# A change to a kernel

A Trainium2 kernel in raw Bass. Each change is traced through the code before it is run; then its result is given, and at the end why.

## The inputs

From the reference program:

~~~python
kernel_name = 'mk_prb_d1_jaxref_r4_a3a1dd'
~~~

The reference program's inputs, by name, type and shape:

~~~text
L0_attn_x: float32 [2, 2048, 256]
L0_attn_Wqk_t: float32 [256, 256]
L0_attn_Wv_t: float32 [256, 256]
L0_attn_Wo_t: float32 [256, 256]
L0_attn_tau_t: float32 [16, 1, 1]
L0_attn_Wqk_c: float32 [256, 256]
L0_attn_Wv_c: float32 [256, 256]
L0_attn_Wo_c: float32 [256, 256]
L0_attn_tau_c: float32 [8, 1, 1]
L0_attn_ln1_w: float32 [256]
L0_attn_ln1_b: float32 [256]
L0_attn_ln2_w: float32 [256]
L0_attn_ln2_b: float32 [256]
L0_attn_gamma1: float32 [256]
L0_attn_gamma2: float32 [256]
L0_ffn_router_W: float32 [256, 8]
L0_ffn_router_b: float32 [8]
L0_ffn_W1: float32 [8, 256, 1024]
L0_ffn_b1: float32 [8, 1024]
L0_ffn_W2: float32 [8, 1024, 256]
L0_ffn_b2: float32 [8, 256]
~~~

## The kernel

This version passes the check below. Parts that the changes do not touch are left out, as marked.

~~~python
from contextlib import ExitStack
import numpy as np
import concourse.bass as bass
from concourse import mybir
F32 = mybir.dt.float32
F32R = mybir.dt.float32r
I32 = mybir.dt.int32
U32 = mybir.dt.uint32
ALU = mybir.AluOpType
ACT = mybir.ActivationFunctionType
AX = mybir.AxisListType
P = 128
EPS = 1e-5
def at_least(eng, sem, value):
    if isinstance(value, int) and value <= 0:
        return
    eng.wait_ge(sem, value)
def apart(eng):
    eng.nop(nofuse=True)
def build(nc, x, Wqk_t, Wv_t, Wo_t, tau_t, Wqk_c, Wv_c, Wo_c, tau_c, ln1_w, ln1_b, ln2_w, ln2_b,
          gamma1, gamma2, router_W, router_b, W1, b1, W2, b2, out):
    NB, S, D = x.shape
    H = tau_t.shape[0]
    CH = tau_c.shape[0]
    DH = D // H
    CD = D // CH
    NE, _, F = W1.shape
    KC = D // P
    FC = F // P
    TOK = NB * S
    TILES = TOK // P
    TB = S // P
    GT = 4
    GROUPS = TILES // GT
    GN = GT * P
    GB = GROUPS // NB
    HC = P // DH
    SLOT_TILES = (TOK - NE) // P + NE
# ... lines 39 to 51 left out
    with ExitStack() as ctx:
        def sb(name, shape, dt=F32):
            return ctx.enter_context(nc.sbuf_tensor(name, shape, dt))
        def sem(name):
            return ctx.enter_context(nc.semaphore(name))
        ps = ctx.enter_context(nc.psum_tensor("ps", [P, 8, 512], F32))
        XNW = sb("XNW", [P, 3 * 2 * KC * F])
        XN = XNW[:, 0:TILES * D].rearrange("p (t d) -> p t d", t=TILES)
        XN_REST = XNW[:, TILES * D:]
        shared = sb("shared", [P, TILES * D])
        Vflat = sb("V", [P, NB * TB * D])
        V = Vflat[:, :].rearrange("p (b m h d) -> p b m h d", b=NB, m=TB, h=H)
        V_rows = Vflat[:, :].rearrange("p (b t n) -> p b t n", b=NB, t=TB)
        AT = Vflat[:, :].rearrange("p (b c n) -> p b c n", b=NB, c=KC)
        YG = shared[:, :].rearrange("p (t d) -> p t d", t=TILES)
        ident = sb("ident", [P, P])
        early = sb("early", [P, 3 * KC * D])
        wo = sb("wo", [P, KC, D])
        wqkc = sb("wqkc", [P, KC, D])
        woc = sb("woc", [P, KC, D])
# ... lines 72 to 79 stand in the diff
        tauc = sb("tauc", [P, KC])
        ones = sb("ones", [P, P])
        blockones = sb("blockones", [P, P])
        diag = sb("diag", [P, CD])
        gate = sb("gate", [P, TILES])
        pos_u = sb("pos_u", [P, TILES], U32)
        emap = sb("emap", [1, SLOT_TILES], I32)
        nhalf = sb("nhalf", [P, 2, GT])
        mv1 = sb("mv1", [P, 2, GT, 2])
        st1 = sb("st1", [P, 2, GT, 6])
        vv = sb("vv", [P, 2, 2, GT])
        ve1 = vv[:, :, 0]
        rs1 = sb("rs1", [P, 2, GT])
        rs_all = sb("rs_all", [P, 2, TILES])
        nmr = sb("nmr", [P, 2, GT])
# ... lines 95 to 102 left out
        def views(area):
            at = [0]
            def take(shape, dt=F32):
                n = int(np.prod(shape))
                words = n if dt == F32 else n // 2
                v = area[:, at[0]:at[0] + words]
                at[0] += words
                assert at[0] <= area.shape[1], at[0]
                if dt != F32:
                    v = v.bitcast(dt)
                if len(shape) > 1:
                    names = "abcdef"[:len(shape)]
                    v = v.rearrange("p (" + " ".join(names) + ") -> p " + " ".join(names),
                                    **{k: s for k, s in zip(names, shape)})
                return v
            return take
        DEEP = 4
        probs = views(shared[:, :])([DEEP, S])
        take = views(shared[:, :])
# ... lines 122 to 127 left out
        take = views(early[:, :])
# ... lines 129 to 131 left out
        take = views(early[:, :])
        xs = take([3, D])
        b2s = take([3, D])
        take = views(work[:, :])
# ... lines 136 to 175 left out
        late_loaded = sem("late_loaded")
# ... lines 177 to 226 left out
        HALF = P // 2
        AUX = 3 * DH
        ROWS = AUX + 4
# ... lines 230 to 233 left out
        def fill_stack(sp, i, hh):
            r0 = i * 2 * DH + hh * DH
            w = w_parts[:, bass.ds(i * 2 + hh, 1), :].rearrange("c h n -> (c h) n")
            for r in range(2):
                at = r * HALF
                for k, part in enumerate((0, 0, 1)):
                    sp.dma_start(stat_raw[at + k * DH:at + (k + 1) * DH, hh], q_parts[part, bass.ds(r0, DH), :]
                                 ).then_inc(stack_loaded[hh], 16)
                for k, part in enumerate((0, 1, 0)):
                    sp.dma_start(mov_raw[at + k * DH:at + (k + 1) * DH, hh].rearrange("d (k n) -> d k n", k=2),
                                 q_parts[part, bass.ds(r0, DH), :].rearrange("d (k r n) -> d r k n", r=2, k=2)[:, r]
                                 ).then_inc(stack_loaded[hh], 16)
                sp.dma_start(stat_raw[at + AUX + 2:at + AUX + 4, hh], w).then_inc(stack_loaded[hh], 16)
                sp.dma_start(mov_raw[at + AUX:at + AUX + 2, hh].rearrange("d (k n) -> d k n", k=2),
                             w.rearrange("d (k r n) -> d r k n", r=2, k=2)[:, r]).then_inc(stack_loaded[hh], 16)
        def fill_v(i, hh):
            head = 2 * i + hh
            nc.gpsimd.tensor_tensor(Vh[:, hh, :, 0:DH], V[:, bass.ds(head // H, 1), :, bass.ds(head % H, 1)]
                                    .rearrange("p b m h d -> p (b h m) d"),
# ... lines 253 to 259 stand in the diff
                def load_x(G, par):
                    at_least(sp, xn_ready, G - 1)
                    at_least(sp, z_ready, G - 1)
                    sp.dma_start(xg[:, par], xt[:, bass.ds(G * GT, GT), :]).then_inc(xload[par], 16)
                def keep(G, par):
                    sp.wait_ge(xn_ready, G + 1)
                    sp.dma_start(XN[:, bass.ds(G * GT, GT), :], xng[:, par]).then_inc(xn_kept[par], 16)
                    sp.dma_start(xn_rows[:, bass.ds(G * GT, GT), :], xng[:, par]).then_inc(xn_kept[par], 16)
                def store_q(G, par):
                    b, tok = G // GB, (G % GB) * GN
                    sp.wait_ge(q_split, G + 1)
                    for part in range(2):
                        sp.dma_start(q_parts[part, bass.ds(b * D, D), bass.ds(tok, GN)]
# ... lines 273 to 281 left out
                def const(dst, src):
                    sp.dma_start(dst, src).then_inc(const_loaded, 16)
# ... lines 284 to 324 left out
            def _(pool):
# ... lines 326 to 373 left out
                pool.wait_ge(v_taken, 2 * GB)
# ... lines 375 to 377 left out
            def _(dve):
                def stats_x(G, par):
# ... lines 380 to 393 left out
                    nc.vector.tensor_scalar(vv[:, par, 1], mv1[:, par, :, 1], 1.0 + EPS, EPS * EPS,
                                            ALU.mult, ALU.add).then_inc(var1_ready, 1)
# ... lines 396 to 406 left out
                def back(G, par):
                    dve.wait_ge(q_taken, 2 * G + 2)
                    at_least(dve, q_stored[par], 2 * 16 * (G // 2))
                    nc.vector.scalar_tensor_tensor(qr, qf, SPLIT, qf, ALU.mult, ALU.subtract).then_inc(rest_ready, 1)
# ... lines 411 to 414 left out
                    nc.vector.tensor_tensor(qp[:, par, 1], qf, qp[:, par, 0], ALU.subtract).then_inc(q_split, 1)
                def back_w(G, par):
                    rows = slice(0, 64)
# ... lines 418 to 426 left out
                    nc.vector.tensor_tensor(w[:, 1], wf[rows], w[:, 0], ALU.subtract).then_inc(w_split, 1)
# ... lines 428 to 438 left out
                nc.vector.tensor_scalar(tau_e[:, :], tau_e[:, :], 2.0 * QK_SCALE, None, ALU.mult).then_inc(scales_made, 1)
# ... lines 440 to 448 left out
                nc.vector.tensor_tensor(rinv, rinv, rs_all[:, 0], ALU.mult).then_inc(rinv_step, 1)
                dve.wait_ge(rinv_step, 2)
                dve.wait_ge(router_done, GROUPS)
                nc.vector.tensor_tensor(lg, ps[:, 2, 0:TILES * NE].rearrange("p (t e) -> p t e", e=NE),
                                        rinv.unsqueeze(2).broadcast_to([P, TILES, NE]), ALU.mult).then_inc(rinv_step, 1)
# ... lines 454 to 459 left out
            def _(act):
                def make_xn(G, par):
                    act.wait_ge(neg_mean_ready, G + 1)
                    at_least(act, xn_kept[par], 32 * (G // 2))
                    for t in range(GT):
                        last = nc.scalar.activation(xng[:, par, t], xg[:, par, t], ACT.Identity,
                                                    bias=nmr[:, par, t:t + 1],
                                                    scale=rs_all[:, 0, bass.ds(G * GT + t, 1)])
                    last.then_inc(xn_ready, 1)
                def take_turned(G, par, k):
# ... lines 470 to 472 left out
                    nc.scalar.copy(zT[:, par, k], ps[:, k]).then_inc(tr_taken, 1)
                def take_q(G, par):
                    for M in range(KC):
                        act.wait_ge(q_ready, 2 * G + M + 1)
# ... lines 477 to 487 left out
                def take_w(G, par):
                    act.wait_ge(w_ready, G + 1)
                    at_least(act, w_split, G)
                    nc.scalar.copy(wf[0:64], ps[0:64, 7]).then_inc(w_taken, 1)
# ... lines 492 to 514 left out
                nc.scalar.copy(bv[:, :], ps[:, 7, D:2 * D]).then_inc(weights_scaled, 1)
# ... lines 516 to 524 left out
                nc.scalar.copy(b1T, ps[:, 0, 0:NE * FC]).then_inc(b1_copied, 1)
                nc.scalar.copy(wvcT[:, :, :], ps[:, 1].rearrange("p (a b) -> p a b", a=KC))
            @block.tensor
            def _(pe):
                def turn(G, par, k):
                    if k == 0:
                        pe.wait_ge(z_ready, G + 1)
                    at_least(pe, tr_taken, 2 * (G - 1) + k + 1)
                    for t in range(GT):
                        last = nc.tensor.transpose(ps[:, k, t * P:(t + 1) * P],
                                                   zg[:, par, t, k * P:(k + 1) * P], ident[:, :])
                    last.then_inc(tr_ready, 1)
# ... lines 537 to 613 left out
        PAIRS = NB * H // 2
        STEPS = 2 * TB
        FIRST = PAIRS - SLOT_TILES // 3
# ... lines 617 to 634 left out
        y_stored = [sem(f"y_stored{k}") for k in range(3)]
# ... lines 636 to 638 left out
        def expert_plan():
            rounds = [[] for _ in range(ROUNDS)]
            for tt in range(3):
                at = 5 * tt
# ... lines 643 to 655 left out
        def bank(k):
# ... lines 657 to 667 left out
        def store_y(i, tt):
            n = 3 * (i - FIRST) + tt
            nc.gpsimd.wait_ge(y_taken, n + 1)
            nc.gpsimd.dma_start(y_slots[bass.ds(n * P, P), :], ysb[:, tt]).then_inc(y_stored[tt], 16)
        def load_xn(tt):
            nc.sync.wait_ge(y_taken, 3 * (PAIRS - 1 - FIRST) + tt + 1)
            for G in HOMES[tt]:
                at = slice(G * GT, (G + 1) * GT)
                nc.sync.dma_start(XN[:, at], xn_rows[:, at]).then_inc(xn_back[tt], 16)
# ... lines 677 to 681 left out
        def norm_o(i, hh):
# ... lines 683 to 687 left out
            nc.vector.tensor_tensor(o[:, :, 0:DH], o[:, :, 0:DH], rec.unsqueeze(2).broadcast_to([P, TB, DH]),
                                    ALU.mult).then_inc(o_scaled, 1)
# ... lines 690 to 692 left out
        with nc.Block() as block:
            @block.sync
            def _(sp):
# ... lines 696 to 698 left out
                def load_tile(i, tt):
                    n = 3 * (i - FIRST) + tt
                    at_least(sp, y_taken, n - 2)
                    e = sp.value_load(emap[0:1, bass.ds(n, 1)], min_val=0, max_val=NE - 1)
                    def get(dst, src):
                        sp.dma_start(dst, src).then_inc(tile_loaded[tt], 16)
                    get(xs[:, tt], x_slots[bass.ds(n * P, P), :])
                    get(w1s[:, tt], W1[bass.ds(e, 1)].rearrange("e (c p) f -> p (e c) f", p=P))
                    get(b1s[:, tt], b1_cols[bass.ds(e, 1)].rearrange("e p c -> (e p) c"))
                    get(w2s[:, tt], W2[bass.ds(e, 1)].rearrange("e (c p) n -> p (e c) n", p=P))
                    get(b2s[:, tt], b2[bass.ds(e, 1), :].broadcast_to([P, D]))
                sp.wait_ge(zero_made, 1)
                sp.dma_start(x_slots.rearrange("(k p) d -> p k d", p=P),
# ... lines 712 to 719 stand in the diff
                                 tau_c.rearrange("h a b -> h (a b)")[h:h + 1, :].broadcast_to([CD, 1])
                                 ).then_inc(late_loaded, 16)
                for par in range(2):
                    sp.wait_ge(q_stored[par], 2 * 16 * GROUPS // 2)
                    sp.wait_ge(w_stored[par], 2 * 16 * GROUPS // 2)
                for i in range(FIRST - 1):
# ... lines 726 to 729 left out
                sp.wait_ge(scattered, 16 * TILES)
                for tt in range(3):
                    load_tile(FIRST, tt)
# ... lines 733 to 750 left out
            def _(pool):
# ... lines 752 to 759 left out
                for t in range(TILES):
# ... lines 761 to 763 left out
                    nc.gpsimd.indirect_dma_start(x_slots, bass.IndirectOffsetOnAxis(ap=pos_u[:, t:t + 1], axis=0),
                                                 XN[:, t], None).then_inc(scattered, 16)
# ... lines 766 to 807 left out
            def _(dve):
# ... lines 809 to 815 left out
                def expert_body(i):
                    rounds = expert_plan()
                    use = use_numbers(rounds)
                    for n in range(ROUNDS):
# ... lines 820 to 823 left out
                        for u in rounds[n]:
                            kind, a, b = u
                            if kind == "y":
                                if b == FC - 1:
                                    dve.wait_ge(y_ready, 3 * (i - FIRST) + a + 1)
# ... lines 829 to 831 left out
                            else:
                                k = use[u]
                                dve.wait_ge(ring_ready, ring_base(i) + k + 1)
                                if kind == "x":
                                    nc.vector.tensor_copy(xsT[:, a, b], ps[:, bank(k), 0:P]).then_inc(ring_taken, 1)
                                else:
                                    nc.vector.tensor_scalar(hT[:, b], ps[:, bank(k), 0:P], b1s[:, a, b:b + 1], 0.0,
                                                            ALU.add, ALU.max).then_inc(ring_taken, 1)
# ... lines 840 to 844 left out
                def mark(ins):
                    n[0] += 1
                    ins.then_inc(dve_route_step, 1)
                    dve.wait_ge(dve_route_step, n[0])
# ... lines 849 to 855 left out
                nc.vector.tensor_tensor(lg, lg, over_experts(mx), ALU.subtract).then_inc(logits_shifted, 1)
# ... lines 857 to 880 left out
                mark(nc.vector.tensor_scalar(s8[:, 5], s8[:, 4], float(P), None, ALU.mult))
                mark(nc.vector.tensor_tensor(cum, cum, cnt, ALU.subtract))
                mark(nc.vector.tensor_tensor(cum, cum, over_tiles(s8[:, 5]), ALU.add))
                mark(nc.vector.tensor_tensor(cum, ps[:, Y, 0:TILES * NE].rearrange("p (t e) -> p t e", e=NE), cum, ALU.add))
                mark(nc.vector.tensor_tensor(cum, cum, mask, ALU.mult))
                mark(nc.vector.tensor_reduce(mx, cum, AX.X, ALU.add))
                ends = s8[0:1, 3].unsqueeze(1).broadcast_to([1, SLOT_TILES, NE])
                mark(nc.vector.tensor_tensor(ek[0:1], io_k[0:1].unsqueeze(2).broadcast_to([1, SLOT_TILES, NE]), ends,
                                             ALU.is_ge))
                mark(nc.vector.tensor_reduce(ek1[0:1], ek[0:1], AX.X, ALU.add))
                mark(nc.vector.tensor_scalar(ek1[0:1], ek1[0:1], float(NE - 1), None, ALU.min))
                mark(nc.vector.tensor_copy(emap[:, :], ek1[0:1]))
                nc.vector.tensor_copy(pos_u[:, :], mx).then_inc(routed, 1)
# ... lines 894 to 899 stand in the diff
                with dve.Fori(1, FIRST) as i:
                    plain_body(i)
                expert_body(FIRST)
                with dve.Fori(FIRST + 1, PAIRS) as i:
                    expert_body(i)
            @block.tensor
            def _(pe):
                def logits(i, s):
# ... lines 908 to 911 left out
                    for half in range(2):
                        at_least(pe, probs_ready, 2 * g + half - 1)
                        for r in range(2):
                            rows = slice(r * HALF, r * HALF + ROWS)
# ... lines 916 to 944 left out
                def expert(i, u, use):
# ... lines 946 to 957 left out
                    if kind == "x":
                        if b == 0:
                            pe.wait_ge(tile_loaded[a], 16 * TILE_DMAS * (i - FIRST + 1))
                        nc.tensor.transpose(ps[:, bank(k), 0:P], xs[:, a, b * P:(b + 1) * P],
                                            ident[:, :]).then_inc(ring_ready, 1)
# ... lines 963 to 983 left out
                pe.wait_ge(o_cleared, 1)
                plain_body(0, route=True)
                with pe.Fori(1, FIRST) as i:
                    plain_body(i)
                expert_body(FIRST)
                with pe.Fori(FIRST + 1, PAIRS - 1) as i:
# ... lines 990 to 1026 stand in the diff
        gram_done = sem("gram_done")
        gram_copied = sem("gram_copied")
# ... lines 1029 to 1034 stand in the diff
        alg_step = sem("alg_step")
        blocks_cleared = sem("blocks_cleared")
        alg_shifted = sem("alg_shifted")
        alg_exp = sem("alg_exp")
        p_ready = sem("p_ready")
        r_ready = sem("r_ready")
# ... lines 1041 to 1047 stand in the diff
        with nc.Block() as block:
            @block.sync
            def _(sp):
                def load(G, par):
                    sp.wait_ge(x_added, G - 1)
                    sp.dma_start(xg[:, par], xt[:, bass.ds(G * GT, GT), :]).then_inc(x_again[par], 16)
                def store(G):
                    sp.wait_ge(fin_taken, 2 * G + 2)
                    sp.dma_start(outt[:, bass.ds(G * GT, GT), :], XN[:, bass.ds(G * GT, GT)]).then_inc(out_stored, 16)
                load_xn(2)
                sp.wait_ge(o_stored, 16 * NCHUNK * NB * H)
                sp.wait_ge(v_copied, NB * H)
                for j in range(NCHUNK):
                    at = slice(j * 512, (j + 1) * 512)
                    sp.dma_start(AT[:, 1, :, at], a_turned[D:2 * D, at].rearrange("(c p) n -> p c n", p=P)
                                 ).then_inc(at_loaded[1], 16)
                with sp.Fori(1, GROUPS // 2) as it:
                    for par in range(2):
                        load(2 * it + par, par)
                with sp.Fori(0, GROUPS) as G:
                    store(G)
                sp.wait_ge(out_stored, 16 * GROUPS)
            @block.gpsimd
            def _(pool):
                def rstd(G, par):
# ... lines 1073 to 1079 stand in the diff
                for tt in (1, 2):
                    store_y(PAIRS - 1, tt)
                store_o(PAIRS - 1, 1)
                for G in range(GROUPS):
                    rstd(G, G % 2)
                    if G == 0:
                        for tt in range(3):
                            pool.wait_ge(y_stored[tt], 16 * (PAIRS - FIRST))
                    if G > 1:
                        add_x(G - 2, G % 2)
# ... lines 1090 to 1110 stand in the diff
                def exp_of(b):
                    act.wait_ge(alg_shifted, b + 1)
                    nc.scalar.activation(ll[:, b], ll[:, b], ACT.Exp).then_inc(alg_exp, 1)
# ... lines 1114 to 1169 stand in the diff
                    for t in range(GT):
                        last = nc.vector.bn_stats(st1[:, par, t], tile(XN, G, t))
                    last.then_inc(stats3_step, 1)
                    dve.wait_ge(stats3_step, 2 * G + 1)
                    for t in range(GT):
                        last = nc.vector.bn_aggr(mv1[:, par, t], st1[:, par, t])
# ... lines 1176 to 1195 stand in the diff
                    ins.then_inc(alg_step, 1)
# ... lines 1197 to 1202 stand in the diff
                    for r in range(P // CD):
                        q = slice(r * CD, (r + 1) * CD)
                        last = nc.vector.tensor_copy(dd[q, b], dots[q, :, q])
                    mark(last)
                    nc.vector.tensor_tensor(dm[:, b], dd[:, b], diag[:, :].unsqueeze(1).broadcast_to([P, KC, CD]),
                                            ALU.mult).then_inc(own_ready, 1)
                    dve.wait_ge(own_ready, b + 1)
                    mark(nc.vector.tensor_reduce(c4[:, b, 0], dm[:, b], AX.X, ALU.add))
                def shifted_logits(b):
                    l = ll[:, b]
                    dve.wait_ge(norms_ready, b + 1)
                    mark(nc.vector.scalar_tensor_tensor(
# ... lines 1215 to 1219 left out
                    nc.vector.tensor_tensor(l, l, wide(c4[:, b, 1]), ALU.subtract).then_inc(alg_shifted, 1)
                def probabilities(b):
                    l = ll[:, b]
                    dve.wait_ge(alg_exp, b + 1)
                    mark(nc.vector.tensor_reduce(c4[:, b, 2], l, AX.X, ALU.add))
                    mark(nc.vector.reciprocal(c4[:, b, 2], c4[:, b, 2]))
                    for r in range(P // CD):
                        q = slice(r * CD, (r + 1) * CD)
                        last = nc.vector.tensor_tensor(pblk[q, b, :, q], l[q],
                                                       c4[q, b, 2].unsqueeze(2).broadcast_to([CD, KC, CD]), ALU.mult)
                    last.then_inc(p_ready, 1)
                def fold(b):
                    dve.wait_ge(m_ready, b + 1)
# ... lines 1233 to 1275 stand in the diff
                        at_least(pe, x1_ready, 2 * (G - 1) + k + 1)
                        for t in range(2):
                            cols = slice(at + (2 * k + t) * P, at + (2 * k + t + 1) * P)
                            for c in range(KC):
# ... lines 1280 to 1320 stand in the diff
                    nc.tensor.matmul(ps[:, D_BANK[b], KC * P:KC * (P + CD)], blockones[:, :],
# ... lines 1322 to 1328 stand in the diff
                    last.then_inc(r_ready, 1)
                def product_m(b):
                    pe.wait_ge(r_copied, b + 1)
                    for k in range(KC):
                        for d in range(KC):
# ... lines 1334 to 1391 stand in the diff
        "ln2_b": "L0_attn_ln2_b", "gamma1": "L0_attn_gamma1", "gamma2": "L0_attn_gamma2",
        "router_W": "L0_ffn_router_W", "router_b": "L0_ffn_router_b", "W1": "L0_ffn_W1", "b1": "L0_ffn_b1",
        "W2": "L0_ffn_W2", "b2": "L0_ffn_b2"}
def kernel(**inputs):
    import numpy as _np
    import concourse.bacc as _bacc
# ... lines 1398 to 1409 left out
~~~

## The check

Each version is built for the chip and then run in the instruction-level simulator with its race detector on. The run must end, and the outputs must be finite and agree with the reference within bounds. A version can fail by a data race, a semaphore race, a deadlock, NaN or inf, wrong values, a read of memory that it has not written, or a refusal by the build. The simulator fills memory that was never written with NaN and refuses most reads of bytes that still belong to an earlier tile. The race detector takes semaphore waits and drains, with what follows from them, as order. Queue order serves between TensorE's matmuls and transposes, except in the row-tile case below; on another engine it does not order a compute instruction's write after an earlier compute instruction's read, whatever the distance. It also counts as data races, when nothing orders them, two engines on one PSUM bank and 32-partition quadrant, reads included; two matmuls from different row tiles of one tiling mode into one bank and quadrant; and two Pool instructions in which different Q7 cores both read or both write the same 16 partitions, the cores being counted from each operand's start partition. A wait on an engine's compute instruction covers its earlier compute instructions. Most reads of SBUF or PSUM bytes last written under another tensor's name are refused, padding included.

## Change 1, to the kernel above

~~~diff
--- before.py
+++ after.py
@@ -72,8 +72,9 @@
         wvcT = sb("wvcT", [P, KC, D])
         l1w = sb("l1w", [P, KC])
         l1b = sb("l1b", [P, KC])
-        l2w = sb("l2w", [P, D])
-        l2b = sb("l2b", [P, D])
+        wqks = sb("wqks", [P, KC, D])
+        l2w = sb("l2w", [P, KC])
+        l2b = sb("l2b", [P, KC])
         g1r = sb("g1r", [P, D])
         g2r = sb("g2r", [P, D])
         tau_e = sb("tau_e", [P, NB * H])
@@ -253,7 +254,7 @@
                                     bv_heads[:, bass.ds(head % H, 1)].broadcast_to([P, TB, DH]), ALU.add
                                     ).then_inc(v_copied, 1)
         N_CONST = 8 + NB
-        N_LATE = 7 + CH
+        N_LATE = 5 + 2 * KC + CH
         with nc.Block() as block:
             @block.sync
             def _(sp):
@@ -712,8 +713,12 @@
                              zero.unsqueeze(1).broadcast_to([P, SLOT_TILES, D])).then_inc(slots_zeroed, 16)
                 for dst, src in ((wo, Wo_t), (wqkc, Wqk_c), (woc, Wo_c)):
                     sp.dma_start(dst[:, :, :], src.rearrange("(c p) n -> p c n", p=P)).then_inc(late_loaded, 16)
-                for dst, src in ((l2w, ln2_w), (l2b, ln2_b), (g1r, gamma1), (g2r, gamma2)):
+                for dst, src in ((g1r, gamma1), (g2r, gamma2)):
                     sp.dma_start(dst[:, :], src.partition_broadcast(P)).then_inc(late_loaded, 16)
+                for c in range(KC):
+                    for dst, src in ((l2w, ln2_w), (l2b, ln2_b)):
+                        sp.dma_start(dst[:, c:c + 1], src[c * P:(c + 1) * P].rearrange("(p a) -> p a", a=1)
+                                     ).then_inc(late_loaded, 16)
                 for h in range(CH):
                     c, r = h // 4, h % 4
                     sp.dma_start(tauc[r * CD:(r + 1) * CD, c:c + 1],
@@ -894,6 +899,8 @@
                 dve.wait_ge(late_loaded, 16 * N_LATE)
                 mark(nc.vector.tensor_tensor(wo[:, :, :], wo[:, :, :],
                                              g1r[:, :].unsqueeze(1).broadcast_to([P, KC, D]), ALU.mult))
+                for c in range(KC):
+                    mark(nc.vector.tensor_scalar(wqks[:, c], wqkc[:, c], l2w[:, c:c + 1], None, ALU.mult))
                 mark(nc.vector.tensor_scalar(tauc[:, :], tauc[:, :], CQ_SCALE, None, ALU.mult))
                 mark(nc.vector.tensor_reduce(diag[:, :], ident[:, :].rearrange("p (a b) -> p b a", b=CD), AX.X, ALU.add))
                 plain_body(0)
@@ -990,37 +997,42 @@
                     expert_body(i)
                 expert_body(PAIRS - 1, True)
         mid.close()
-        late = sb("late", [P, 15616])
-        take = views(late[:, :])
-        a2T = [take([TOK])]
-        a2g = take([2, GT, D])
-        pblk = take([NB, KC, P])
-        dd = take([NB, KC, CD])
-        dm = take([NB, KC, CD])
-        ll = take([NB, KC, CD])
-        c4 = take([NB, 3, KC])
-        take([1900])
-        a2T.append(take([TOK]))
-        a2s = take([2, KC, GN])
+        late = sb("late", [P, 16000])
+        def place(at, shape):
+            n = int(np.prod(shape))
+            return views(late[:, at:at + n])(shape)
+        a2T = [place(0, [TOK]), place(8752, [TOK])]
+        z2g = place(4096, [2, GT, D + 1])
+        pblk = place(6152, [NB, KC, P])
+        dd = place(7712, [NB, KC, CD])
+        dm = place(7840, [NB, KC, CD])
+        ll = place(7968, [NB, KC, CD])
+        c4 = place(8096, [NB, 3, KC])
+        gcorner = place(8112, [NB, P])
+        srow = place(12848, [NB, D])
+        bqrow = place(13360, [D])
+        trow = place(14400, [NB, D])
         take_m = views(XN_REST)
-        gram = take_m([NB, KC, D])
+        gz = take_m([NB, 2 * D - P + 2])
         t1 = take_m([NB, KC, D])
         rr = take_m([NB, KC, D])
         mb = take_m([NB, KC, D])
+        S0, G1, S1 = D, D + 1, D + 1 + P
         T_BANK, D_BANK, R_BANK, M_BANK = (6, 5), (7, 7), (4, 4), (6, 5)
         FIN = (2, 0)
-        def use_a2(G):
-            return 2 * G
-        gathered = sem("gathered")
+        gathered = [sem(f"gathered{G}") for G in range(GROUPS)]
         ring3_ready = sem("ring3_ready")
         ring3_taken = sem("ring3_taken")
         wo_ready = sem("wo_ready")
         x1_ready = sem("x1_ready")
         stats3_step = sem("stats3_step")
-        a2_step = sem("a2_step")
         var3_ready = sem("var3_ready")
         rstd3_ready = sem("rstd3_ready")
-        a2_ready = sem("a2_ready")
+        neg_mean3_ready = sem("neg_mean3_ready")
+        z2_ready = sem("z2_ready")
+        ones_set = sem("ones_set")
+        bq_ready = sem("bq_ready")
+        bq_copied = sem("bq_copied")
         expert_added = sem("expert_added")
         x_added = sem("x_added")
         gram_cleared = sem("gram_cleared")
@@ -1029,6 +1041,8 @@
         corner_turned = sem("corner_turned")
         t_ready = sem("t_ready")
         t_copied = sem("t_copied")
+        tlast_ready = sem("tlast_ready")
+        trow_ready = sem("trow_ready")
         dots_ready = sem("dots_ready")
         own_ready = sem("own_ready")
         norms_ready = sem("norms_ready")
@@ -1041,7 +1055,6 @@
         r_copied = sem("r_copied")
         m_ready = sem("m_ready")
         mb_ready = sem("mb_ready")
-        staged = sem("staged")
         fin_ready = sem("fin_ready")
         fin_taken = sem("fin_taken")
         out_stored = sem("out_stored")
@@ -1073,7 +1086,7 @@
                     pool.wait_ge(var3_ready, G + 1)
                     nc.gpsimd.tensor_tensor(rs1[:, par], ve1[:, par], nhalf[:, 0], ALU.pow).then_inc(rstd3_ready, 1)
                 def add_x(G, par):
-                    pool.wait_ge(a2_ready, G + 1)
+                    pool.wait_ge(z2_ready, G + 1)
                     pool.wait_ge(x_again[par], 16 * (G // 2) + 16)
                     xv = XN[:, G * GT:(G + 1) * GT]
                     nc.gpsimd.tensor_tensor(xv, xv, xg[:, par], ALU.add).then_inc(x_added, 1)
@@ -1090,21 +1103,30 @@
                     for t in range(G * GT, (G + 1) * GT):
                         nc.gpsimd.indirect_dma_start(YG[:, t], None, y_slots,
                                                      bass.IndirectOffsetOnAxis(ap=pos_u[:, t:t + 1], axis=0)
-                                                     ).then_inc(gathered, 16)
+                                                     ).then_inc(gathered[G], 16)
                 add_x(GROUPS - 2, 0)
                 add_x(GROUPS - 1, 1)
             @block.scalar
             def _(act):
-                def take_a2(G, par):
+                def make_z2(G, par):
+                    act.wait_ge(neg_mean3_ready, G + 1)
+                    if G >= 2:
+                        act.wait_ge(ring3_ready, 2 * (G - 2) + KC)
+                    for t in range(GT):
+                        last = nc.scalar.activation(z2g[:, par, t, 0:D], XN[:, G * GT + t], ACT.Identity,
+                                                    bias=nmr[:, par, t:t + 1], scale=rs1[:, par, t:t + 1])
+                    last.then_inc(z2_ready, 1)
+                def take_a2(G):
                     for c in range(KC):
-                        act.wait_ge(ring3_ready, use_a2(G) + c + 1)
-                        nc.scalar.copy(a2T[c][:, G * GN:(G + 1) * GN], ps[:, c]).then_inc(ring3_taken, 1)
+                        act.wait_ge(ring3_ready, 2 * G + c + 1)
+                        nc.scalar.activation(a2T[c][:, G * GN:(G + 1) * GN], ps[:, c], ACT.Identity,
+                                             bias=l2b[:, c:c + 1], scale=l2w[:, c:c + 1]).then_inc(ring3_taken, 1)
                 def take_gram(b):
                     act.wait_ge(gram_done, GB * (b + 1))
-                    bank = ps[:, 4 + b].rearrange("p (c n) -> p c n", c=KC)
-                    nc.scalar.copy(gram[:, b], bank).then_inc(gram_copied, 1)
+                    nc.scalar.copy(gz[:, b], ps[:, 4 + b, 0:2 * D - P + 2]).then_inc(gram_copied, 1)
                     act.wait_ge(corner_turned, b + 1)
-                    nc.scalar.copy(gram[:, b, 1, 0:P], bank[:, 1, 0:P]).then_inc(gram_copied, 1)
+                    nc.scalar.copy(gcorner[:, b], ps[:, T_BANK[b], 0:P])
+                    nc.scalar.copy(srow[0:1, b], ps[0:1, T_BANK[b], P:P + D]).then_inc(gram_copied, 1)
                 def take_t(b):
                     act.wait_ge(t_ready, b + 1)
                     nc.scalar.copy(t1[:, b].rearrange("p c n -> p (c n)"), ps[:, T_BANK[b]]).then_inc(t_copied, 1)
@@ -1114,56 +1136,53 @@
                 def take_r(b):
                     act.wait_ge(r_ready, b + 1)
                     nc.scalar.copy(rr[:, b].rearrange("p c n -> p (c n)"), ps[:, R_BANK[b]]).then_inc(r_copied, 1)
-                def stage_f(G, par):
-                    at_least(act, fin_ready, 2 * (G - 1))
-                    nc.scalar.copy(a2s[:, par, 0], a2T[0][:, bass.ds(G * GN, GN)])
-                    nc.scalar.copy(a2s[:, par, 1], a2T[1][:, bass.ds(G * GN, GN)]).then_inc(staged, 1)
-                for G in range(GB):
-                    take_a2(G, G % 2)
+                act.wait_ge(bq_ready, 1)
+                nc.scalar.copy(bqrow[0:1], ps[0:1, D_BANK[0], 0:D]).then_inc(bq_copied, 1)
+                make_z2(0, 0)
+                make_z2(1, 1)
+                for G in range(GB - 1):
+                    take_a2(G)
+                    make_z2(G + 2, G % 2)
+                take_a2(GB - 1)
                 take_gram(0)
                 take_t(0)
-                for tt in range(3):
-                    act.wait_ge(y_stored[tt], 16 * (PAIRS - FIRST))
-                take_a2(GROUPS - 4, 0)
-                take_a2(GROUPS - 3, 1)
+                make_z2(GROUPS - 3, 1)
+                take_a2(GROUPS - 4)
+                make_z2(GROUPS - 2, 0)
+                take_a2(GROUPS - 3)
                 exp_of(0)
-                stage_f(0, 0)
-                stage_f(1, 1)
-                take_a2(GROUPS - 2, 0)
+                make_z2(GROUPS - 1, 1)
+                take_a2(GROUPS - 2)
                 take_r(0)
-                take_a2(GROUPS - 1, 1)
+                take_a2(GROUPS - 1)
                 take_gram(1)
                 take_t(1)
-                stage_f(2, 0)
                 exp_of(1)
-                stage_f(3, 1)
                 take_r(1)
-                with act.Fori(GB // 2, GROUPS // 2) as it:
-                    for par in range(2):
-                        stage_f(2 * it + par, par)
             @block.vector
             def _(dve):
                 turn_o(PAIRS - 1, 1)
                 dve.wait_ge(o_turned, NB * H)
                 nc.vector.memset(ps[:, 4:6], 0.0).then_inc(gram_cleared, 1)
+                nc.vector.memset(z2g[:, :, :, D:D + 1], 1.0).then_inc(ones_set, 1)
                 norm_o(PAIRS - 1, 1)
                 def tile(v, G, t):
-                    return v[:, bass.ds(G * GT + t, 1)].rearrange("p a d -> p (a d)")
-                def add_expert(G, par):
+                    return v[:, G * GT + t]
+                def add_expert(G):
                     dve.wait_ge(x_added, G + 1)
+                    dve.wait_ge(gathered[G], 16 * GT)
                     for t in range(GT):
                         last = nc.vector.scalar_tensor_tensor(tile(XN, G, t), tile(YG, G, t),
-                                                              gate[:, bass.ds(G * GT + t, 1)], tile(XN, G, t),
+                                                              gate[:, G * GT + t:G * GT + t + 1], tile(XN, G, t),
                                                               ALU.mult, ALU.add)
                     last.then_inc(expert_added, 1)
-                    dve.wait_ge(expert_added, G + 1)
                 def make_x1(G, par):
                     for tt in range(3):
                         if G in HOMES[tt]:
                             dve.wait_ge(xn_back[tt], 16 * len(HOMES[tt]))
                     for k in range(2):
                         dve.wait_ge(wo_ready, 2 * G + k + 1)
-                        xv = XN[:, bass.ds(G * GT + 2 * k, 2)]
+                        xv = XN[:, G * GT + 2 * k:G * GT + 2 * k + 2]
                         nc.vector.tensor_tensor(xv, ps[:, 2 + k].rearrange("p (t d) -> p t d", t=2), xv,
                                                 ALU.add).then_inc(x1_ready, 1)
                     dve.wait_ge(x1_ready, 2 * G + 2)
@@ -1176,20 +1195,11 @@
                     last.then_inc(stats3_step, 1)
                     dve.wait_ge(stats3_step, 2 * G + 2)
                     nc.vector.tensor_scalar(ve1[:, par], mv1[:, par, :, 1], EPS, None, ALU.add).then_inc(var3_ready, 1)
-                def make_a2(G, par):
-                    at_least(dve, gram_done, G - 1)
-                    if G >= 2:
-                        dve.wait_ge(ring3_ready, use_a2(G - 2) + KC)
-                    for t in range(GT):
-                        last = nc.vector.scalar_tensor_tensor(a2g[:, par, t], tile(XN, G, t), mv1[:, par, t, 0:1],
-                                                              l2w[:, :], ALU.subtract, ALU.mult)
-                    last.then_inc(a2_step, 1)
+                def make_nmr(G, par):
                     dve.wait_ge(rstd3_ready, G + 1)
-                    dve.wait_ge(a2_step, G + 1)
-                    for t in range(GT):
-                        last = nc.vector.scalar_tensor_tensor(a2g[:, par, t], a2g[:, par, t], rs1[:, par, t:t + 1],
-                                                              l2b[:, :], ALU.mult, ALU.add)
-                    last.then_inc(a2_ready, 1)
+                    at_least(dve, z2_ready, G - 1)
+                    nc.vector.scalar_tensor_tensor(nmr[:, par], mv1[:, par, :, 0], -1.0, rs1[:, par], ALU.mult, ALU.mult
+                                                   ).then_inc(neg_mean3_ready, 1)
                 n = [0]
                 def mark(ins):
                     n[0] += 1
@@ -1197,6 +1207,11 @@
                     dve.wait_ge(alg_step, n[0])
                 def wide(v):
                     return v.unsqueeze(2).broadcast_to([P, KC, CD])
+                def last_row(b):
+                    dve.wait_ge(tlast_ready, b + 1)
+                    dve.wait_ge(bq_copied, 1)
+                    nc.vector.scalar_tensor_tensor(trow[0:1, b], bqrow[0:1], float(S), ps[0:1, R_BANK[b], 0:D],
+                                                   ALU.mult, ALU.add).then_inc(trow_ready, 1)
                 def own_dots(b):
                     dots = ps[:, D_BANK[b], 0:KC * P].rearrange("p (k c) -> p k c", k=KC)
                     dve.wait_ge(dots_ready, b + 1)
@@ -1233,43 +1248,56 @@
                     nc.vector.tensor_tensor(mb[:, b], ps[:, M_BANK[b]].rearrange("p (c n) -> p c n", c=KC),
                                             g2r[:, :].unsqueeze(1).broadcast_to([P, KC, D]), ALU.mult
                                             ).then_inc(mb_ready, 1)
-                def final(G, par):
-                    add_expert(G, par)
+                def final(G):
+                    dve.wait_ge(expert_added, G + 1)
                     for k in range(2):
                         dve.wait_ge(fin_ready, 2 * G + k + 1)
-                        xv = XN[:, bass.ds(G * GT + 2 * k, 2)]
-                        nc.vector.tensor_tensor(xv, ps[:, FIN[par] + k].rearrange("p (t d) -> p t d", t=2), xv,
+                        xv = XN[:, G * GT + 2 * k:G * GT + 2 * k + 2]
+                        nc.vector.tensor_tensor(xv, ps[:, FIN[G % 2] + k].rearrange("p (t d) -> p t d", t=2), xv,
                                                 ALU.add).then_inc(fin_taken, 1)
-                make_x1(0, 0)
+                def x1(G):
+                    make_x1(G, G % 2)
+                    make_nmr(G, G % 2)
+                x1(0)
                 nc.vector.memset(pblk, 0.0).then_inc(blocks_cleared, 1)
-                for G in range(GB + 1):
-                    make_x1(G + 1, (G + 1) % 2)
-                    make_a2(G, G % 2)
-                make_x1(GROUPS - 2, 0)
-                make_a2(GROUPS - 3, 1)
+                for G in range(1, GB + 1):
+                    x1(G)
+                add_expert(0)
+                x1(GROUPS - 3)
+                add_expert(1)
+                x1(GROUPS - 2)
+                last_row(0)
+                add_expert(2)
                 own_dots(0)
-                make_a2(GROUPS - 2, 0)
+                x1(GROUPS - 1)
                 shifted_logits(0)
-                make_x1(GROUPS - 1, 1)
+                add_expert(3)
                 dve.wait_ge(blocks_cleared, 1)
                 probabilities(0)
-                make_a2(GROUPS - 1, 1)
                 fold(0)
-                dve.wait_ge(gathered, 16 * TILES)
-                final(0, 0)
+                last_row(1)
+                final(0)
                 own_dots(1)
-                final(1, 1)
+                add_expert(4)
+                final(1)
                 shifted_logits(1)
+                add_expert(5)
                 probabilities(1)
-                final(2, 0)
+                final(2)
                 fold(1)
-                final(3, 1)
-                with dve.Fori(GB // 2, GROUPS // 2) as it:
-                    for par in range(2):
-                        final(2 * it + par, par)
+                add_expert(6)
+                final(3)
+                add_expert(7)
+                for G in range(GB, GROUPS):
+                    final(G)
             @block.tensor
             def _(pe):
-                def project(G, par):
+                def shift_row():
+                    for c in range(KC):
+                        last = nc.tensor.matmul(ps[0:1, D_BANK[0], 0:D], l2b[:, c:c + 1], wqkc[:, c],
+                                                start=(c == 0), stop=(c == KC - 1))
+                    last.then_inc(bq_ready, 1)
+                def project(G):
                     b, at = G // GB, (G % GB) * GN
                     pe.wait_ge(at_loaded[b], 16 if b == 0 else 16 * NCHUNK)
                     for k in range(2):
@@ -1280,41 +1308,56 @@
                                 last = nc.tensor.matmul(ps[:, 2 + k, t * D:(t + 1) * D], AT[:, b, c, cols], wo[:, c],
                                                         start=(c == 0), stop=(c == KC - 1))
                         last.then_inc(wo_ready, 1)
-                def turn_a2(G, par):
-                    pe.wait_ge(a2_ready, G + 1)
+                def turn_a2(G):
                     for c in range(KC):
-                        at_least(pe, ring3_taken, use_a2(G) + c - 1)
+                        at_least(pe, ring3_taken, 2 * G + c - 1)
                         for t in range(GT):
-                            last = nc.tensor.transpose(ps[:, c, t * P:(t + 1) * P], a2g[:, par, t, c * P:(c + 1) * P],
-                                                       ident[:, :])
+                            last = nc.tensor.transpose(ps[:, c, t * P:(t + 1) * P],
+                                                       z2g[:, G % 2, t, c * P:(c + 1) * P], ident[:, :])
                         last.then_inc(ring3_ready, 1)
-                def gram_of(G, par):
-                    pe.wait_ge(a2_ready, G + 1)
+                def gram_of(G):
+                    pe.wait_ge(z2_ready, G + 1)
                     bank = ps[:, 4 + G // GB]
                     for t in range(GT):
-                        nc.tensor.matmul(bank[:, 0:D], a2g[:, par, t, 0:P], a2g[:, par, t],
-                                         start=False, stop=False, skip_group_check=True)
-                        last = nc.tensor.matmul(bank[:, D + P:2 * D], a2g[:, par, t, P:D], a2g[:, par, t, P:D],
+                        z = z2g[:, G % 2, t]
+                        nc.tensor.matmul(bank[:, 0:G1], z[:, 0:P], z, start=False, stop=False, skip_group_check=True)
+                        last = nc.tensor.matmul(bank[:, G1:S1 + 1], z[:, P:D], z[:, P:D + 1],
                                                 start=False, stop=False, skip_group_check=True)
                     last.then_inc(gram_done, 1)
                 def corner(b):
                     pe.wait_ge(gram_copied, 2 * b + 1)
-                    nc.tensor.transpose(ps[:, 4 + b, D:D + P], gram[:, b, 0, P:D], ident[:, :]).then_inc(corner_turned, 1)
+                    nc.tensor.transpose(ps[:, T_BANK[b], 0:P], gz[:, b, P:D], ident[:, :])
+                    for c, at in enumerate((S0, S1)):
+                        last = nc.tensor.matmul(ps[0:1, T_BANK[b], (c + 1) * P:(c + 2) * P], gz[:, b, at:at + 1],
+                                                ident[:, :], start=True, stop=True)
+                    last.then_inc(corner_turned, 1)
                 def product_t(b):
+                    pe.wait_ge(bq_copied, 1)
                     pe.wait_ge(gram_copied, 2 * b + 2)
+                    rows = ((gz[:, b, 0:P], gcorner[:, b]), (gz[:, b, P:D], gz[:, b, G1:S1]))
                     for M in range(KC):
                         for c in range(KC):
-                            last = nc.tensor.matmul(ps[:, T_BANK[b], M * D:(M + 1) * D], gram[:, b, c, M * P:(M + 1) * P],
-                                                    wqkc[:, c], start=(c == 0), stop=(c == KC - 1))
+                            nc.tensor.matmul(ps[:, T_BANK[b], M * D:(M + 1) * D], rows[M][c], wqks[:, c],
+                                             start=(c == 0), stop=False)
+                        last = nc.tensor.matmul(ps[:, T_BANK[b], M * D:(M + 1) * D], srow[0:1, b, M * P:(M + 1) * P],
+                                                bqrow[0:1], start=False, stop=True)
                     last.then_inc(t_ready, 1)
+                    at_least(pe, r_copied, b)
+                    for c, at in enumerate((S0, S1)):
+                        last = nc.tensor.matmul(ps[0:1, R_BANK[b], 0:D], gz[:, b, at:at + 1], wqks[:, c],
+                                                start=(c == 0), stop=(c == KC - 1))
+                    last.then_inc(tlast_ready, 1)
                 def product_dots(b):
                     pe.wait_ge(t_copied, b + 1)
+                    pe.wait_ge(trow_ready, b + 1)
                     at_least(pe, alg_shifted, b)
                     for M in range(KC):
+                        cols = slice(M * P, (M + 1) * P)
                         for c in range(KC):
-                            last = nc.tensor.matmul(ps[:, D_BANK[b], M * P:(M + 1) * P],
-                                                    wqkc[:, c, M * P:(M + 1) * P], t1[:, b, c, M * P:(M + 1) * P],
-                                                    start=(c == 0), stop=(c == KC - 1))
+                            nc.tensor.matmul(ps[:, D_BANK[b], cols], wqks[:, c, cols], t1[:, b, c, cols],
+                                             start=(c == 0), stop=False)
+                        last = nc.tensor.matmul(ps[:, D_BANK[b], cols], bqrow[0:1, cols], trow[0:1, b, cols],
+                                                start=False, stop=True)
                     last.then_inc(dots_ready, 1)
                 def product_norms(b):
                     pe.wait_ge(own_ready, b + 1)
@@ -1322,7 +1365,7 @@
                                      dm[:, b].rearrange("p k c -> p (k c)"), start=True, stop=True).then_inc(norms_ready, 1)
                 def product_r(b):
                     pe.wait_ge(p_ready, b + 1)
-                    at_least(pe, r_copied, b)
+                    pe.wait_ge(trow_ready, b + 1)
                     for c in range(KC):
                         last = nc.tensor.matmul(ps[:, R_BANK[b], c * D:(c + 1) * D], pblk[:, b, c], woc[:, c],
                                                 start=True, stop=True)
@@ -1334,58 +1377,53 @@
                             last = nc.tensor.matmul(ps[:, M_BANK[b], k * D:(k + 1) * D], wvcT[:, d, k * P:(k + 1) * P],
                                                     rr[:, b, d], start=(d == 0), stop=(d == KC - 1))
                     last.then_inc(m_ready, 1)
-                def finals(G, par):
-                    b = G // GB
-                    pe.wait_ge(staged, G + 1)
+                def finals(G):
+                    pe.wait_ge(mb_ready, G // GB + 1)
                     for k in range(2):
                         at_least(pe, fin_taken, 2 * (G - 2) + k + 1)
                         for t in range(2):
+                            cols = slice(G * GN + (2 * k + t) * P, G * GN + (2 * k + t + 1) * P)
                             for c in range(KC):
-                                last = nc.tensor.matmul(ps[:, FIN[par] + k, t * D:(t + 1) * D],
-                                                        a2s[:, par, c, (2 * k + t) * P:(2 * k + t + 1) * P],
-                                                        mb[:, bass.ds(b, 1), c].rearrange("p a n -> p (a n)"),
-                                                        start=(c == 0), stop=(c == KC - 1))
+                                last = nc.tensor.matmul(ps[:, FIN[G % 2] + k, t * D:(t + 1) * D], a2T[c][:, cols],
+                                                        mb[:, G // GB, c], start=(c == 0), stop=(c == KC - 1))
                         last.then_inc(fin_ready, 1)
-                def turn(G, par):
-                    gram_of(G, par)
-                    turn_a2(G, par)
-                    project(G + 3, 1 - par)
+                shift_row()
+                for G in range(3):
+                    project(G)
                 pe.wait_ge(gram_cleared, 1)
-                for G in range(3):
-                    project(G, G % 2)
+                pe.wait_ge(ones_set, 1)
                 for G in range(GB):
-                    turn(G, G % 2)
+                    gram_of(G)
+                    turn_a2(G)
+                    project(G + 3)
                 corner(0)
                 product_t(0)
-                gram_of(GROUPS - 4, 0)
+                gram_of(GROUPS - 4)
                 product_dots(0)
-                turn_a2(GROUPS - 4, 0)
-                project(GROUPS - 1, 1)
-                gram_of(GROUPS - 3, 1)
-                turn_a2(GROUPS - 3, 1)
+                turn_a2(GROUPS - 4)
+                project(GROUPS - 1)
+                gram_of(GROUPS - 3)
+                turn_a2(GROUPS - 3)
                 product_norms(0)
-                gram_of(GROUPS - 2, 0)
-                turn_a2(GROUPS - 2, 0)
+                gram_of(GROUPS - 2)
+                turn_a2(GROUPS - 2)
                 product_r(0)
                 product_m(0)
-                gram_of(GROUPS - 1, 1)
-                turn_a2(GROUPS - 1, 1)
+                gram_of(GROUPS - 1)
+                turn_a2(GROUPS - 1)
                 corner(1)
                 product_t(1)
                 pe.wait_ge(ring3_taken, 2 * GROUPS)
-                pe.wait_ge(mb_ready, 1)
-                finals(0, 0)
+                finals(0)
                 product_dots(1)
-                finals(1, 1)
+                finals(1)
                 product_norms(1)
-                finals(2, 0)
+                finals(2)
                 product_r(1)
-                finals(3, 1)
+                finals(3)
                 product_m(1)
-                pe.wait_ge(mb_ready, 2)
-                with pe.Fori(GB // 2, GROUPS // 2) as it:
-                    for par in range(2):
-                        finals(2 * it + par, par)
+                for G in range(GB, GROUPS):
+                    finals(G)
 _INS = {"x": "L0_attn_x", "Wqk_t": "L0_attn_Wqk_t", "Wv_t": "L0_attn_Wv_t", "Wo_t": "L0_attn_Wo_t",
         "tau_t": "L0_attn_tau_t", "Wqk_c": "L0_attn_Wqk_c", "Wv_c": "L0_attn_Wv_c", "Wo_c": "L0_attn_Wo_c",
         "tau_c": "L0_attn_tau_c", "ln1_w": "L0_attn_ln1_w", "ln1_b": "L0_attn_ln1_b", "ln2_w": "L0_attn_ln2_w",
~~~

### Trace

**Step 1, the hunks in order.**
- Hunk 1: new SBUF `wqks`; `l2w` and `l2b` shrink from [P, D] to [P, KC].
- Hunk 2: `N_LATE` becomes `5 + 2*KC + CH`.
- Hunk 3: `l2w`, `l2b` are loaded as columns on `late_loaded`.
- Hunk 4: Vector makes `wqks` from `wqkc` and `l2w`.
- Hunks 5 to 7: `late` is laid out by `place`; new `z2g`, `gz`, `gcorner`, `srow`, `bqrow`, `trow`; `a2s`, `gram`, `a2g` go; `gathered` becomes a list; new semaphores `neg_mean3_ready`, `z2_ready`, `ones_set`, `bq_ready`, `bq_copied`, `tlast_ready`, `trow_ready`; `a2_step`, `a2_ready`, `staged` go.
- Hunks 8 and 9: Pool `add_x` waits on `z2_ready`; gathers increment `gathered[G]`.
- Hunks 9 and 10: Scalar makes `z2g` (`make_z2`), scales in `take_a2`, copies `gz`, `gcorner`, `srow`, `bqrow`; its `y_stored` waits and `stage_f` go.
- Hunks 10 to 13: Vector loses `make_a2`, gains `make_nmr`, `last_row`, a ones memset and a new order.
- Hunks 13 to 16: TensorE gains `shift_row`, sum columns, K=1 matmuls, `trow` products; `finals` reads `a2T` directly.

**Step 2, loads and counts.** Old late DMAs: three weights, four vectors and CH, so 7 + CH. New: three, two, 2·KC = 4 and CH, so 5 + 2·KC + CH. Vector waits for `16 * N_LATE` before `wqks` is written. The scalar operand `l2w[:, c:c+1]` is [P, 1], which Vector takes. This agrees.

**Step 3, sizes.** The calls show GROUPS = 8, GB = 4, KC = 2 and D = 256. `z2g` holds 2·4·257 = 2056 words, 4096 to 6152, where `pblk` starts and runs to 6664. `dd`, `dm`, `ll` and `c4` end at 8108; `gcorner` is 8112 to 8368; `a2T[1]` is 8752 to 12848; `srow` ends at 13360, `bqrow` at 13616, `trow` at 14912. None overlap, and 16000 is enough. Which mid buffers (`ysb`, `o`) lie under the gaps is in omitted lines, so nothing is concluded. `gz` takes 772 words of `XN_REST`, less than the 1024 of `gram`.

**Step 4, algebra and Gram bank.** G1 = 257 and S1 = 385. The first matmul fills 0:257, with the sum in column 256; the second fills 257:386, with its sum in 385. The copy covers 386 columns. For M = 0 the pair is G00 and `gcorner` = G01 transposed; for M = 1 it is G01 and G11. T = G·Ws + s·bq, `trow` = sᵀWs + S·bq, and dots = WsᵀT + bqᵀ·trow, which is the full product of the shifted rows. `a2T` gets z·w + b per feature partition. Values are right if the order holds.

**Step 5, bits in banks 4 and 5.** Gram matmuls use `start=False` onto memset zeros. The Trainium skill's PSUM page says that with zero data, accumulate and overwrite agree. Does any `start=True` clear bits mid-group? `tlast` of batch 0 goes to bank 4 after `gram_copied` reaches 2, when that Gram is finished; batch 1 accumulates in bank 5 and `corner(1)` waits for `gram_copied >= 3`. No.

**Step 6, banks 4, 6 and 7 across engines.** `shift_row` writes row 0 of bank 7; Scalar copies it, and `product_t` waits for `bq_copied`, so `product_dots(0)` follows. Bank 6: `product_t(0)` waits for `gram_copied >= 2`, placed on the `srow` copy, which covers `gcorner`. Bank 4: `tlast(1)` waits for `r_copied >= 1`, and `product_r(b)` waits for `trow_ready >= b + 1`, after Vector's read. These are ordered. Bank users left over from the previous block are not fully printed.

**Step 7, `z2g` slots.** `make_z2(2)` waits for `ring3_ready >= 2`, that is `turn_a2(0)` complete, and `gram_of(0)` is ahead of it on TensorE. The ones column is written once and TensorE waits for `ones_set`. Reuse of the slot is safe.

**Step 8, `nmr` slots.** `make_nmr(2)` overwrites `nmr[:, 0]`, which `make_z2(0)` reads. It does `at_least(dve, z2_ready, 1)`, so `make_z2(0)` has finished. Closed by that line.

**Step 9, `rs1` slots.** `make_z2` also has `scale=rs1[:, par, t:t + 1]`, so this read has moved from Vector to Scalar. The writer is Pool: `pool.wait_ge(var3_ready, G + 1)`, then the pow into `rs1[:, par]`. Is `make_z2(0)` complete before `rstd(2)` writes `rs1[:, 0]`?
- Formerly Vector read `rs1` in `make_a2(0)`, ahead of the `make_x1(2)` that raises `var3_ready` to 3, and a wait on a compute instruction covers its engine's earlier compute instructions. That path no longer covers the reader.
- Pool's order is `rstd(0)`, the `y_stored` waits, gathers 0, `rstd(1)`, gathers 1, `rstd(2)`, and only then `add_x(0)`, the first wait on `z2_ready >= 1`. `rstd(2)` comes before it.
- `rstd(2)` waits for `var3_ready >= 3`. Vector reaches that through `x1(0)`, the `pblk` memset, `x1(1)` and `make_x1(2)`. `make_nmr(0)` and `make_nmr(1)` ask for `z2_ready` at least −1 and 0, which emit no wait. The `z2_ready >= 1` wait stands in `make_nmr(2)`, after `var3_ready` 3, and that needs `rstd3_ready >= 3` first.
- `make_x1(2)` waits for `xn_back` (DMA), `wo_ready` 5 and 6, `x1_ready` and `stats3_step`. TensorE raises `wo_ready` 5 and 6 in `project(2)`, which stands before `gram_of(0)`, the first TensorE wait on `z2_ready`. `project(2)` itself waits only for `at_loaded` and `x1_ready`.

So no chain leads from Scalar's read in `make_z2(0)` to Pool's write in `rstd(2)`.

**Step 10, middle and last trips.** For `rstd(5)` against `make_z2(3)`: Pool has done `add_x(2)`, giving `z2_ready >= 3`, which covers groups 0 to 2 only. `make_nmr(4)` on Vector also asks for 3. `project(5)` follows `gram_of(2)`, again 3. Group 3 is uncovered. For `rstd(7)` against `make_z2(5)`: `add_x(4)` and `make_nmr(6)` give 5, covering group 4; `project(7)` follows `gram_of(4)`, also 5. But Vector has more between: `add_expert(2)` waits for `x_added >= 3`, only `z2_ready >= 3`; `own_dots(0)` waits for `dots_ready`, after `gram_of(4)`. Group 5 also stays uncovered. The gap recurs with the loop.

**Step 11, remaining places.** `add_expert(G)` waits for `x_added` and for `gathered[G] >= 64`, four DMAs of 16, so each gather group has its own count. `add_x(G)` waits for `z2_ready >= G + 1`, so XN is not changed under Scalar. `finals(0)` waits for `ring3_taken >= 16` and `mb_ready`, covering all `a2T` writes and the use of banks 0 and 1. `trow` is read after `trow_ready`; `last_row(0)` on Vector comes after `x1(6)`, whose rows and z2 slots TensorE and Scalar supply before `product_dots(0)` blocks: `make_nmr(6)` needs `z2_ready >= 5`, which needs only `turn_a2(2)`, and `project(6)` precedes `corner(0)`. No cycle appears.

**Step 12, forecast.** The decisive fault is the Pool write of `rs1[:, 0]` in `rstd(2)` with no order after Scalar's read in `make_z2(0)`. The printed lines leave no wait between them, and a detector that counts waits should report it even where timing keeps the values right. It comes early in the last block. Hidden layout faults are only possible. A data race is forecast.

Verdict before the run: it fails with a data race (chance of passing: 7 in 100).

### Result

The version failed with a data race.

~~~text
RaceCondition: Single-core race (core 0)
WRITE(rs1) without proper synchronization with prior op READ(rs1) which is Activation instruction #1141, but this WRITE is only synchronized with Activation instructions through #1139.
Prior Instruction I-6240 : ACT Activation wait:S[neg_mean3_ready]>=1 out=[dt.float32@late_set+4096:[[16000, 128], [1, 256]]] in=[dt.float32@XNW_set:[[12288, 128], [1, 256]], dt.float32@nmr_set:[[8, 128], [1, 1]], dt.float32@rs1_set:[[8, 128], [1, 1]], 0] func=ActivationFunctionType.Identity 
Current Instruction I-6128 :  PL TensorTensor wait:S[var3_ready]>=3 out=[dt.float32@rs1_set:[[8, 128], [1, 4]]] in=[dt.float32@vv_set:[[16, 128], [1, 4]], dt.float32@nhalf_set:[[8, 128], [1, 4]]] op=AluOpType.pow  update:S[rstd3_ready]++1
~~~

## Trying a fix

Steps 9 and 10 found this: the WRITE(rs1) behind `var3_ready` >= 3 is `rstd(2)`, and the READ, ACT behind `neg_mean3_ready` >= 1, is `make_z2(0)`. The repair must make Pool wait, ahead of each reuse of an `rs1` slot, for `make_z2(G - 2)`, that is `z2_ready` of G - 1.

~~~diff
--- before.py
+++ after.py
@@ -1085,4 +1085,5 @@
                 def rstd(G, par):
                     pool.wait_ge(var3_ready, G + 1)
+                    at_least(pool, z2_ready, G - 1)
                     nc.gpsimd.tensor_tensor(rs1[:, par], ve1[:, par], nhalf[:, 0], ALU.pow).then_inc(rstd3_ready, 1)
                 def add_x(G, par):
~~~

For every G from 2 the write in `rstd(G)` follows the increment of `make_z2(G - 2)`, the last Scalar reader of that slot. A cycle is unlikely: `add_x(G - 2)` asks Pool for the same count next, and `make_nmr(G)`, which consumes `rstd3_ready`, asks Vector for it too. No space changes. The remaining risk is a later fault that the stop at `rstd(2)` hid, such as a layout overlap in left-out lines or the row products. Chance of passing: 86 in 100.

The patched version passed the check.

The pass bears out the missing order and the forecast of no cycle; it ran in the simulator, and the patched version was not run on a chip. The patch cures the fault: for G of 2 and above it makes `rstd(G)` wait for the last reader of its slot, and nothing later. It gives up the overlap of that pow with `make_z2(G - 2)`; the change stays whole. The printed lines show no second place to mend.

## Why change 1 failed

The rule is in the check's text: semaphore waits, with what follows from them, count as order. Before the change `make_a2` read `rs1` on Vector, ahead of the `make_x1` that released Pool, so that release covered the read.

The Trainium skill's architecture overview calls unsynced concurrent access to the same memory a real hazard. On a chip group 0 could be scaled by group 2's values if Scalar lagged (not run).

The trace in hindsight. The forecast was right, and step 9 decided it. Recounting step 10 holds: before `rstd(5)` only `z2_ready` 3 is assured and before `rstd(7)` only 5, while 4 and 6 are needed. `rstd(3)`, `rstd(4)` and `rstd(6)`, which step 10 does not list, are short by one as well; the one line covers them all. Step 3 left the mid buffers under the gaps open, and step 6 the earlier bank users; the patched version differs only by the added wait, so in that simulated run neither failed the check.

To carry over. When a read of a reused buffer moves to another engine, recheck that buffer's next writer: the wait that covered the old reader's engine may not cover the new one.
